# Reordering of the weight-preparation prologue across the DMA, ScalarE, VectorE and TensorE streams, with the second chunk's D roll brought forward

A Trainium2 kernel in raw Bass, reviewed for correctness before it was run.

## The reference

~~~python
import numpy as np
import jax
import jax.numpy as jnp
def _softmax(x, axis=-1):
    return jax.nn.softmax(x, axis=axis)
def _gelu(x):
    return jax.nn.gelu(x, approximate=True)
def _silu(x):
    return jax.nn.silu(x)
def _sigmoid(x):
    return jax.nn.sigmoid(x)
def _layernorm(x, axis=-1, eps=1e-05):
    m = jnp.mean(x, axis=axis, keepdims=True)
    v = jnp.var(x, axis=axis, keepdims=True)
    return (x - m) / jnp.sqrt(v + eps)
def _scatter_add(tgt, idx, src, axis=0):
    return tgt.at[idx].add(src)
def _segment_sum(src, seg, n):
    return jax.ops.segment_sum(src, seg, n)
kernel_name = 'mk_rec_standalone_d1_rec_r8_e3acd2'
def setup_inputs(seed: int=0):
    np.random.seed(seed)
    _w = jnp.asarray
    def _rec_inputs():
        import jax
        import jax.numpy as jnp
        _rk = jax.random.key(seed)
        r_x0 = -0.000292821 + 1.00034 * jax.random.normal(jax.random.fold_in(_rk, 1), (512, 32, 64), jnp.float32)
        return r_x0
    r_x0 = _rec_inputs()
    def _L0_rec_setup():
        import jax, jax.numpy as jnp
        import numpy as np
        BATCH, FIELD, EMB = (256, 32, 64)
        LAYER_SIZES = [64, 64, 64]
        OUT_DIM = 1
        FINAL_DIM = sum(LAYER_SIZES)
        def _cin_layer(W, b, xk, x0):
            return jnp.einsum('ohm,bhd,bmd->bod', W, xk, x0) + b[None, :, None]
        key = jax.random.key(seed)
        ks = jax.random.split(key, 10)
        inp = {'x0': jax.random.normal(ks[0], (BATCH, FIELD, EMB), dtype=jnp.float32), 'W1': jax.random.normal(ks[1], (LAYER_SIZES[0], FIELD, FIELD), dtype=jnp.float32) * 0.05, 'b1': jax.random.normal(ks[2], (LAYER_SIZES[0],), dtype=jnp.float32) * 0.05, 'W2': jax.random.normal(ks[3], (LAYER_SIZES[1], LAYER_SIZES[0], FIELD), dtype=jnp.float32) * 0.05, 'b2': jax.random.normal(ks[4], (LAYER_SIZES[1],), dtype=jnp.float32) * 0.05, 'W3': jax.random.normal(ks[5], (LAYER_SIZES[2], LAYER_SIZES[1], FIELD), dtype=jnp.float32) * 0.05, 'b3': jax.random.normal(ks[6], (LAYER_SIZES[2],), dtype=jnp.float32) * 0.05, 'W_out': jax.random.normal(ks[7], (FINAL_DIM, OUT_DIM), dtype=jnp.float32) * 0.05, 'b_out': jax.random.normal(ks[8], (OUT_DIM,), dtype=jnp.float32) * 0.05}
        return inp
    _L0_rec_all = _L0_rec_setup()
    _L0_rec_in = {k: v for k, v in _L0_rec_all.items() if k in ('W1', 'b1', 'W2', 'b2', 'W3', 'b3', 'W_out', 'b_out')}
    del _L0_rec_all
    return {'r_x0': r_x0, 'L0_rec_W1': _L0_rec_in['W1'], 'L0_rec_b1': _L0_rec_in['b1'], 'L0_rec_W2': _L0_rec_in['W2'], 'L0_rec_b2': _L0_rec_in['b2'], 'L0_rec_W3': _L0_rec_in['W3'], 'L0_rec_b3': _L0_rec_in['b3'], 'L0_rec_W_out': _L0_rec_in['W_out'], 'L0_rec_b_out': _L0_rec_in['b_out']}
def reference(r_x0, L0_rec_W1, L0_rec_b1, L0_rec_W2, L0_rec_b2, L0_rec_W3, L0_rec_b3, L0_rec_W_out, L0_rec_b_out):
    import jax
    import jax.numpy as jnp
    def _L0_rec_ref(x0, W1, b1, W2, b2, W3, b3, W_out, b_out):
        import jax, jax.numpy as jnp
        import numpy as np
        BATCH, FIELD, EMB = (256, 32, 64)
        LAYER_SIZES = [64, 64, 64]
        OUT_DIM = 1
        FINAL_DIM = sum(LAYER_SIZES)
        def _cin_layer(W, b, xk, x0):
            return jnp.einsum('ohm,bhd,bmd->bod', W, xk, x0) + b[None, :, None]
        h1 = _cin_layer(W1, b1, x0, x0)
        h2 = _cin_layer(W2, b2, h1, x0)
        h3 = _cin_layer(W3, b3, h2, x0)
        stacked = jnp.concatenate([h1, h2, h3], axis=1)
        pooled = stacked.sum(axis=2)
        return pooled @ W_out + b_out
    y = _L0_rec_ref(r_x0, L0_rec_W1, L0_rec_b1, L0_rec_W2, L0_rec_b2, L0_rec_W3, L0_rec_b3, L0_rec_W_out, L0_rec_b_out)
    return y
_drawn_inputs = setup_inputs
def setup_inputs(seed=0):
    import zlib
    import numpy as np
    out = dict(_drawn_inputs(seed))
    spreads = {}
    factors = {'L0_rec_b2': 6.441}
    for name, (base, spread) in spreads.items():
        noise = np.random.default_rng([zlib.crc32(name.encode()), seed]).standard_normal(out[name].shape)
        drawn = base * np.exp(spread * noise) if base else spread * noise
        out[name] = jnp.asarray(drawn.astype(out[name].dtype))
    for name, factor in factors.items():
        out[name] = (out[name] * factor).astype(out[name].dtype)
    return out
~~~

## The kernel before

This version passed the check below.

~~~python
from contextlib import ExitStack
import numpy as np
import concourse.bass as bass
from concourse import mybir
F32 = mybir.dt.float32
F32R = mybir.dt.float32r
ALU = mybir.AluOpType
ACT = mybir.ActivationFunctionType
AX_X = mybir.AxisListType.X
P = 128
FIELDS = 32
UNITS = 64
QUADS = P // FIELDS
ROLLS = ((1, 2, 3, 4), (6, 9, 11, 14), (12, 13, 15, 16))
B, C, D = range(3)
AB, AC, DD, BC = range(4)
TILES = 4
PRODUCTS = (AB, AC, BC)
TURN = {t: n + 1 for n, t in enumerate(PRODUCTS)}
HI_TURN = {DD: 1, AB: 2, AC: 3, BC: 4}
BANK = 512
def constants():
    row, col = np.arange(P)[:, None], np.arange(P)[None, :]
    own = row % FIELDS == col % FIELDS
    rolled_c, rolled_d = (row % FIELDS == (col % FIELDS + np.array(ROLLS[i])[col // FIELDS]) % FIELDS for i in (C, D))
    is_x = row < 2 * FIELDS
    rolls = np.concatenate([is_x & rolled_c, is_x & (own | rolled_d)], 1)
    excess = -1.0 * (col >= 2 * FIELDS) * (own | rolled_d.T)
    turns = np.concatenate([np.eye(P), np.eye(P) / 2, excess], 1)
    g = np.arange(QUADS)[None, :]
    half = row // UNITS
    picks = [(g // 2 == s) & (g % 2 == half) for s in range(2)] + [row // FIELDS == g]
    return turns.astype(np.float32), rolls.astype(np.float32), np.concatenate(picks, 1).astype(np.float32)
def build(nc, x, W1, b1, W2, b2, W3, b3, W_out, b_out, turns_in, rolls_in, picks_in, y):
    BATCH, _, EMB = x.shape
    BJ = 16
    COLS = BJ * EMB
    HALVES = COLS // BANK
    GRANULES = BATCH // (QUADS * BJ)
    CHUNKS = GRANULES * QUADS
    MM = FIELDS * FIELDS
    HOM = UNITS * FIELDS
    PAIRS = QUADS // 2
    KINDS = 4
    with ExitStack() as ctx:
        def sb(name, shape, dt=F32):
            return ctx.enter_context(nc.sbuf_tensor(name, shape, dt))
        def sem(name):
            return ctx.enter_context(nc.semaphore(name))
        acc = ctx.enter_context(nc.psum_tensor("acc", [P, 4, BANK], F32))
        rolled = ctx.enter_context(nc.psum_tensor("rolled", [P, 2, HALVES, BANK], F32))
        x_all = sb("x_all", [P, GRANULES * COLS])
        x_rep = sb("x_rep", [P, QUADS, COLS])
        b_rep = sb("b_rep", [P, QUADS, COLS])
        parts = sb("parts", [P, KINDS, COLS])
        stack = sb("stack", [P, QUADS, COLS], F32R)
        z = sb("z", [P, TILES, COLS])
        z_hi = sb("z_hi", [P, 2, TILES, COLS], F32R)
        z_lo = sb("z_lo", [P, 2, TILES, COLS], F32R)
        late = sb("late", [P, 4, COLS])
        hq = late[:, 0:2, :]
        q_sb = late[:, 2:4, :]
        hq_sum = sb("hq_sum", [P, 2, GRANULES * BJ])
        x_sum = sb("x_sum", [P, GRANULES * BJ])
        turns = sb("turns", [P, 3, P])
        eye, eye_half, excess = (turns[:, i, :] for i in range(3))
        rolls = sb("rolls", [P, 2, P], F32R)
        picks = sb("picks", [P, 3, QUADS])
        cols = sb("cols", [P, 8])
        w3_col = sb("w3_col", [P, 1])
        v_w2 = sb("v_w2", [UNITS, FIELDS + 1])
        v_rep = sb("v_rep", [UNITS, QUADS, FIELDS])
        low = sb("low", [P, KINDS, FIELDS])
        w_hi = sb("w_hi", [P, TILES, P], F32R)
        w_lo = sb("w_lo", [P, TILES, P], F32R)
        w_dd = sb("w_dd", [P, P])
        low_hi = sb("low_hi", [P, P], F32R)
        low_lo = sb("low_lo", [P, P], F32R)
        beta = sb("beta", [P, 1])
        beta_pick = sb("beta_pick", [P, QUADS])
        b23 = sb("b23", [P, P])
        w23 = sb("w23", [P, QUADS])
        y_sb = sb("y_sb", [P, QUADS])
        DIAG = 2 * FIELDS + 1
        setup = x_all[:, 3 * COLS:]
        wg = setup[:, 0:FIELDS * DIAG]
        w2_sb = setup[0:UNITS, 2 * MM:4 * MM]
        w3_sb = setup[UNITS:P, 2 * MM:4 * MM]
        sym = setup[:, 4 * MM:4 * MM + TILES * P].rearrange("p (t k m) -> p t k m", k=QUADS, m=FIELDS)
        BC0, BC1 = ROLLS[C][0] - ROLLS[B][0], ROLLS[C][3] - ROLLS[B][3]
        sym_bc = setup[:, 4 * MM + TILES * P:4 * MM + TILES * P + (BC1 - BC0 + 1) * 2 * FIELDS].rearrange(
            "p (k m) -> p k m", m=2 * FIELDS)
        rolls_f = parts[:, 3, 0:2 * P]
        wgt = late[:].rearrange("p a b -> p (a b)")[:, 0:FIELDS * DIAG]
        def rows64(t):
            return t[:, 0:2 * MM].rearrange("p (m c) -> p m c", c=2 * FIELDS)
        def diagonals(t):
            return t.rearrange("p (m c) -> p c m", c=DIAG)
        w3_in, w2_in, w1_in, consts_in = sem("w3_in"), sem("w2_in"), sem("w1_in"), sem("consts_in")
        w3_col_in, w2_col_in, cols_late_in, rolls_read, low_zero = sem("w3_col_in"), sem("w2_col_in"), sem("cols_late_in"), sem("rolls_read"), sem("low_zero")
        v_done, v_copied, g_done, g_copied = sem("v_done"), sem("v_copied"), sem("g_done"), sem("g_copied")
        wg_doubled, wgt_done, sym_done, low_done = (
            sem("wg_doubled"), sem("wgt_done"), sem("sym_done"), sem("low_done"))
        table_in, half_done = sem("table_in"), sem("half_done")
        dd_turned, dd_copied, turned, low_turned = sem("dd_turned"), sem("dd_copied"), sem("turned"), sem("low_turned")
        hi_done, weights_ready, rolls_ready = sem("hi_done"), sem("weights_ready"), sem("rolls_ready")
        x_in = sem("x_in")
        x_hi_done, x_lo_done = sem("x_hi_done"), sem("x_lo_done")
        sq_done, sq_hi_done, sq_lo_done = sem("sq_done"), sem("sq_hi_done"), sem("sq_lo_done")
        stack_in = [sem(f"stack_in{g}") for g in range(QUADS)]
        first_in = [sem(f"first_in{p}") for p in range(PAIRS)]
        rep_in = [sem(f"rep_in{p}") for p in range(PAIRS)]
        b_in = [sem(f"b_in{p}") for p in range(PAIRS)]
        early_first_in, early_rep_in, early_b_in, early_b_rest_in = (
            sem("early_first_in"), sem("early_rep_in"), sem("early_b_in"), sem("early_b_rest_in"))
        def rep_count(G, p):
            return 16 * ((QUADS - 1) * (G + 1) - (p == 0))
        c_rolled, d_rolled, squared, z_done = sem("c_rolled"), sem("d_rolled"), sem("squared"), sem("z_done")
        hi_ready, lo_ready, square_lo_ready, z_used = (
            sem("hi_ready"), sem("lo_ready"), sem("square_lo_ready"), sem("z_used"))
        stack_used, q_ready, hq_done, summed, x_summed = (
            sem("stack_used"), sem("q_ready"), sem("hq_done"), sem("summed"), sem("x_summed"))
        beta_ready, tail_ready, y_done, y_ready, y_out = (
            sem("beta_ready"), sem("tail_ready"), sem("y_done"), sem("y_ready"), sem("y_out"))
        def over_granules(engine, body):
            body(0, True, False)
            with engine.Fori(1, GRANULES - 1) as G:
                body(G, False, False)
            body(GRANULES - 1, False, True)
        G_BANKS, G_FIELDS = 4, FIELDS // 4
        g_psum = acc[UNITS:P, :, 0:G_FIELDS * (FIELDS + 1)].rearrange("p a (b c) -> p a b c", c=FIELDS + 1)
        def x_cols(G):
            return x_all[:, bass.ds(G * COLS, COLS)]
        block = ctx.enter_context(nc.Block())
        @block.sync
        def _(sp):
            x_dram = x.rearrange("(G j g) m d -> G (g m) j d", j=BJ, g=QUADS)
            def load_x(G):
                sp.dma_start(x_cols(G).rearrange("p (j d) -> p j d", d=EMB),
                             x_dram[bass.ds(G, 1)].rearrange("o p j d -> (o p) j d")).then_inc(x_in, 16)
            sp.dma_start(w3_sb, W3.rearrange("o h m -> o (h m)")).then_inc(w3_in, 16)
            load_x(0)
            sp.dma_start(rolls_f, rolls_in).then_inc(rolls_read, 16)
            def first_quadrant(G, p, first):
                if not first:
                    sp.wait_ge(z_done, len(PRODUCTS) * (QUADS * (G - 1) + 2 * p + 1) + TURN[AC])
                    sp.nop(nofuse=True)
                for g in (2 * p, 2 * p + 1):
                    sp.dma_start(x_rep[0:FIELDS, g, :],
                                 x_all[FIELDS * g:FIELDS * (g + 1), bass.ds(G * COLS, COLS)]).then_inc(first_in[p], 16)
            def other_quadrants(G, p):
                sp.wait_ge(first_in[p], 32 * (G + 1))
                sp.nop(nofuse=True)
                pair = slice(2 * p, 2 * p + 2)
                for k in range(1, QUADS):
                    sp.dma_start(x_rep[FIELDS * k:FIELDS * (k + 1), pair, :], x_rep[0:FIELDS, pair, :]).then_inc(rep_in[p], 16)
            def b_tiles(G, p, first):
                if not first:
                    sp.wait_ge(z_done, len(PRODUCTS) * (QUADS * (G - 1) + 2 * p + 2))
                    sp.nop(nofuse=True)
                sp.wait_ge(rep_in[p], rep_count(G, p))
                sp.nop(nofuse=True)
                pair = slice(2 * p, 2 * p + 2)
                for k, roll in enumerate(ROLLS[B]):
                    sp.dma_start(b_rep[FIELDS * k:FIELDS * (k + 1), pair, :],
                                 x_rep[roll:roll + FIELDS, pair, :]).then_inc(b_in[p], 16)
            def stack_kinds(G, g, first, kinds=range(KINDS)):
                if not first:
                    sp.wait_ge(stack_used, QUADS * (G - 1) + g + 1)
                    sp.nop(nofuse=True)
                for k in kinds:
                    if g == 0:
                        sp.wait_ge((x_hi_done, x_lo_done, sq_hi_done, sq_lo_done)[k], G + 1)
                        sp.nop(nofuse=True)
                    sp.dma_start(stack[FIELDS * k:FIELDS * (k + 1), g, :].bitcast(F32),
                                 parts[FIELDS * g:FIELDS * (g + 1), k, :]).then_inc(stack_in[g], 16)
            def first_pair():
                sp.wait_ge(x_in, 16)
                for k in range(2):
                    sp.dma_start(x_rep[FIELDS * k:FIELDS * (k + 1), 0, :], x_all[0:FIELDS, 0:COLS]).then_inc(early_first_in, 16)
                stack_kinds(0, 0, True, range(3))
                sp.wait_ge(early_first_in, 32)
                for k in range(2):
                    roll = ROLLS[B][k]
                    sp.dma_start(b_rep[FIELDS * k:FIELDS * (k + 1), 0, :], x_rep[roll:roll + FIELDS, 0, :]).then_inc(early_b_in, 16)
                stack_kinds(0, 0, True, range(3, KINDS))
                sp.dma_start(rows64(wg)[0:UNITS, :, 0:FIELDS], W1).then_inc(w1_in, 16)
                sp.dma_start(turns[:].rearrange("p t c -> p (t c)"), turns_in).then_inc(consts_in, 16)
                for k in range(QUADS):
                    sp.dma_start(x_rep[FIELDS * k:FIELDS * (k + 1), 1, :], x_all[FIELDS:2 * FIELDS, 0:COLS]
                                 ).then_inc(first_in[0] if k < 2 else rep_in[0], 16)
                sp.wait_ge(first_in[0], 32)
                for k, roll in enumerate(ROLLS[B]):
                    sp.dma_start(b_rep[FIELDS * k:FIELDS * (k + 1), 1, :], x_rep[roll:roll + FIELDS, 1, :]).then_inc(b_in[0], 16)
            def granule(G, first, last):
                if first:
                    first_pair()
                else:
                    other_quadrants(G, 0)
                    b_tiles(G, 0, first)
                    stack_kinds(G, 0, first)
                if not last:
                    load_x(G + 1)
                stack_kinds(G, 1, first)
                first_quadrant(G, 1, first)
                stack_kinds(G, 2, first)
                other_quadrants(G, 1)
                stack_kinds(G, 3, first)
                b_tiles(G, 1, first)
                if not last:
                    sp.wait_ge(x_in, 16 * (G + 2))
                    sp.nop(nofuse=True)
                    first_quadrant(G + 1, 0, False)
            over_granules(sp, granule)
            sp.wait_ge(y_ready, 1)
            sp.dma_start(y.rearrange("(p g) o -> p (g o)", g=QUADS), y_sb[:]).then_inc(y_out, 16)
            sp.wait_ge(y_out, 16)
        @block.gpsimd
        def _(pool):
            pool.dma_start(picks[:].rearrange("p a b -> p (a b)"), picks_in).then_inc(cols_late_in, 16)
            pool.dma_start(cols[0:UNITS, 3:4], b2.rearrange("(p o) -> p o", o=1)).then_inc(cols_late_in, 16)
            pool.dma_start(cols[UNITS:P, 3:4], b3.rearrange("(p o) -> p o", o=1)).then_inc(cols_late_in, 16)
            pool.dma_start(cols[:, 4:5], W_out[UNITS:3 * UNITS, :]).then_inc(cols_late_in, 16)
            pool.dma_start(cols[:, 5:6], b_out.rearrange("(p o) -> p o", o=1).to_broadcast((P, 1))).then_inc(cols_late_in, 16)
            pool.dma_start(cols[0:UNITS, 0:1], b1.rearrange("(p o) -> p o", o=1)).then_inc(cols_late_in, 16)
            pool.dma_start(cols[UNITS:P, 0:1], W_out[0:UNITS, :]).then_inc(cols_late_in, 16)
            pool.wait_ge(x_in, 16)
            for k in range(2, QUADS):
                pool.dma_start(x_rep[FIELDS * k:FIELDS * (k + 1), 0, :], x_all[0:FIELDS, 0:COLS]).then_inc(early_rep_in, 16)
            pool.wait_ge(early_first_in, 32)
            for k in range(2, QUADS):
                roll = ROLLS[B][k]
                pool.dma_start(b_rep[FIELDS * k:FIELDS * (k + 1), 0, :], x_rep[roll:roll + FIELDS, 0, :]
                               ).then_inc(early_b_rest_in, 16)
            def lows(c, s, first):
                for t in PRODUCTS:
                    pool.wait_ge(hi_ready, TILES * c + HI_TURN[t])
                    if not first:
                        pool.wait_ge(z_used, TILES * (c - 2) + t + 1)
                    nc.gpsimd.tensor_tensor(z_lo[:, s, t, :], z[:, t, :], z_hi[:, s, t, :].bitcast(F32),
                                            ALU.subtract).then_inc(lo_ready, 1)
            def granule(G, first, last):
                for g in range(QUADS):
                    lows(QUADS * G + g, g % 2, first and g < 2)
            over_granules(pool, granule)
        @block.scalar
        def _(act):
            act.dma_start(w3_col[UNITS:P, :], W_out[2 * UNITS:3 * UNITS, :]).then_inc(w3_col_in, 16)
            act.dma_start(v_w2[:, FIELDS:FIELDS + 1], W_out[UNITS:2 * UNITS, :]).then_inc(w2_col_in, 16)
            act.dma_start(w2_sb, W2.rearrange("o h m -> o (h m)")).then_inc(w2_in, 16)
            def x_high(G, first):
                act.wait_ge(x_in, 16 * G + 16)
                if not first:
                    for g in range(QUADS):
                        act.wait_ge(stack_in[g], 16 * KINDS * G)
                act.nop(nofuse=True)
                nc.scalar.activation(parts[:, 0, :].bitcast(F32R), x_cols(G), ACT.Copy).then_inc(x_hi_done, 1)
            def square_high(G):
                nc.scalar.activation(parts[:, 2, :].bitcast(F32R), x_cols(G), ACT.Square).then_inc(sq_hi_done, 1)
            def square_full(G):
                nc.scalar.activation(parts[:, 3, :], x_cols(G), ACT.Square).then_inc(sq_done, 1)
            def highs(c, s, t, first):
                act.wait_ge(z_done, len(PRODUCTS) * c + TURN[t])
                if not first:
                    act.wait_ge(z_used, TILES * (c - 2) + t + 1)
                nc.scalar.activation(z_hi[:, s, t, :], z[:, t, :], ACT.Copy).then_inc(hi_ready, 1)
            def squares(c, s, first):
                act.wait_ge(d_rolled, c + 1)
                if not first:
                    act.wait_ge(z_used, TILES * (c - 2) + DD + 1)
                d = rolled[:, 1, :, :].rearrange("p a b -> p (a b)")
                nc.scalar.activation(z_hi[:, s, DD, :], d, ACT.Square).then_inc(hi_ready, 1)
                if s or not first:
                    act.wait_ge(square_lo_ready, c)
                nc.scalar.activation(z[:, DD, :], d, ACT.Square).then_inc(squared, 1)
            def q_out(c, s, first):
                act.wait_ge(z_used, TILES * (c + 1))
                if not first:
                    act.wait_ge(hq_done, c - 1)
                nc.scalar.activation(q_sb[0:UNITS, s, :], acc[UNITS:P, 2 * s:2 * s + 2, :].rearrange("p a b -> p (a b)"),
                                     ACT.Identity, bias=cols[UNITS:P, 0:1]).then_inc(q_ready, 1)
            act.wait_ge(low_zero, 1)
            nc.scalar.activation(low[0:UNITS, 2:4, :], low[0:UNITS, 0:2, :], ACT.Square).then_inc(table_in, 1)
            x_high(0, True)
            act.wait_ge(rolls_ready, 1)
            square_high(0)
            square_full(0)
            squares(0, 0, True)
            highs(0, 0, AB, True)
            for part in range(2):
                act.wait_ge(g_done, part + 1)
                nc.scalar.activation(
                    rows64(wg)[UNITS:P, 16 * part:16 * (part + 1), 0:FIELDS].rearrange("p (a b) c -> p a b c", a=2),
                    g_psum[:, 2 * part:2 * part + 2, :, 0:FIELDS], ACT.Copy).then_inc(g_copied, 1)
                if part == 0:
                    highs(0, 0, AC, True)
            act.wait_ge(g_copied, 2)
            act.wait_ge(w1_in, 16)
            nc.scalar.activation(rows64(wgt)[:, :, FIELDS:FIELDS + FIELDS // 2],
                                 rows64(wg)[:, 0:FIELDS // 2, 0:FIELDS].rearrange("p r m -> p m r"),
                                 ACT.Copy).then_inc(wgt_done, 1)
            highs(0, 0, BC, True)
            act.wait_ge(low_turned, 1)
            nc.scalar.activation(low_hi[:], acc[:, 3, 0:P], ACT.Copy).then_inc(hi_done, 1)
            act.wait_ge(turned, 1)
            nc.scalar.activation(w_hi[:].rearrange("p t c -> p (t c)"), acc[:, 2, :], ACT.Copy).then_inc(hi_done, 1)
            act.wait_ge(cols_late_in, 7 * 16)
            def granule(G, first, last):
                for g in range(QUADS):
                    c = QUADS * G + g
                    if last and g == QUADS - 1:
                        continue
                    squares(c + 1, (g + 1) % 2, first and g == 0)
                    highs(c + 1, (g + 1) % 2, AB, first and g == 0)
                    if g == 0 and not last:
                        x_high(G + 1, False)
                    highs(c + 1, (g + 1) % 2, AC, first and g == 0)
                    if g == 0 and not last:
                        square_high(G + 1)
                    q_out(c, g % 2, first and g < 2)
                    highs(c + 1, (g + 1) % 2, BC, first and g == 0)
                    if g == 0 and not last:
                        square_full(G + 1)
            over_granules(act, granule)
            for h in range(HALVES):
                act.wait_ge(half_done, h + 1)
                nc.scalar.activation(q_sb[0:UNITS, 1, h * BANK:(h + 1) * BANK], acc[UNITS:P, 2 + h, :],
                                     ACT.Identity, bias=cols[UNITS:P, 0:1]).then_inc(q_ready, 1)
        @block.vector
        def _(dve):
            def x_low(G):
                dve.wait_ge(x_hi_done, G + 1)
                nc.vector.tensor_tensor(parts[:, 1, :].bitcast(F32R), x_cols(G), parts[:, 0, :],
                                        ALU.subtract).then_inc(x_lo_done, 1)
            def sq_low(G):
                dve.wait_ge(sq_done, G + 1)
                nc.vector.tensor_tensor(parts[:, 3, :].bitcast(F32R), parts[:, 3, :], parts[:, 2, :],
                                        ALU.subtract).then_inc(sq_lo_done, 1)
            def sum_x(G):
                dve.wait_ge(x_in, 16 * G + 16)
                nc.vector.tensor_reduce(x_sum[:, bass.ds(G * BJ, BJ)], x_cols(G).rearrange("p (j d) -> p j d", d=EMB),
                                        AX_X, ALU.add).then_inc(x_summed, 1)
            def monomials(c, G, g, t, first):
                if t == AB and first:
                    dve.wait_ge(early_first_in, 32)
                    dve.wait_ge(early_rep_in, 32)
                    dve.wait_ge(early_b_in, 32)
                    dve.wait_ge(early_b_rest_in, 32)
                elif t == AB:
                    dve.wait_ge(rep_in[g // 2], rep_count(G, g // 2))
                    dve.wait_ge(b_in[g // 2], 16 * QUADS * (G + 1))
                if t == AC:
                    dve.wait_ge(c_rolled, c + 1)
                if not first:
                    dve.wait_ge(lo_ready, len(PRODUCTS) * (c - 1) + TURN[t])
                a, b = x_rep[:, g, :], b_rep[:, g, :]
                one, other = (a, b) if t == AB else (rolled[:, 0, :, :].rearrange("p a b -> p (a b)"), a if t == AC else b)
                nc.vector.tensor_tensor(z[:, t, :], one, other, ALU.mult).then_inc(z_done, 1)
            def square_low(c, s, first):
                dve.wait_ge(squared, c + 1)
                if not first:
                    dve.wait_ge(z_used, TILES * (c - 2) + DD + 1)
                nc.vector.tensor_tensor(z_lo[:, s, DD, :], z[:, DD, :], z_hi[:, s, DD, :].bitcast(F32),
                                        ALU.subtract).then_inc(square_lo_ready, 1)
            def h_times_q(c, s, G, pair_slot, slot_taken):
                dve.wait_ge(q_ready, c + 1)
                if slot_taken:
                    dve.wait_ge(summed, 2 * G + pair_slot - 1)
                nc.vector.scalar_tensor_tensor(
                    out=hq[UNITS * s:UNITS * (s + 1), pair_slot, :],
                    in0=acc[0:UNITS, 2 * s:2 * s + 2, :].rearrange("p a b -> p (a b)"), scalar=cols[0:UNITS, 0:1],
                    in1=q_sb[0:UNITS, s, :], op0=ALU.add, op1=ALU.mult).then_inc(hq_done, 1)
            def sum_hq(G, pair_slot):
                dve.wait_ge(hq_done, QUADS * G + 2 * pair_slot + 2)
                nc.vector.tensor_reduce(hq_sum[:, pair_slot, bass.ds(G * BJ, BJ)],
                                        hq[:, pair_slot, :].rearrange("p (j d) -> p j d", d=EMB),
                                        AX_X, ALU.add).then_inc(summed, 1)
            nc.vector.memset(low[0:UNITS, 0:2, :], 0.0).then_inc(low_zero, 1)
            dve.wait_ge(rolls_read, 16)
            nc.vector.tensor_copy(rolls[:].rearrange("p t c -> p (t c)"), rolls_f).then_inc(rolls_ready, 1)
            x_low(0)
            sq_low(0)
            dve.wait_ge(v_done, 1)
            nc.vector.tensor_copy(v_w2[:, 0:FIELDS], acc[0:UNITS, 0, 0:FIELDS]).then_inc(v_copied, 1)
            nc.vector.tensor_copy(v_rep[:], acc[0:UNITS, 0, 0:FIELDS].unsqueeze(1).to_broadcast((UNITS, QUADS, FIELDS))
                                  ).then_inc(v_copied, 1)
            monomials(0, 0, 0, AB, True)
            monomials(0, 0, 0, AC, True)
            monomials(0, 0, 0, BC, True)
            dve.wait_ge(g_copied, 2)
            for k in range(2):
                nc.vector.tensor_copy(low[UNITS:P, k, :].rearrange("p (a b) -> p a b", a=G_BANKS),
                                      g_psum[:, :, :, FIELDS]).then_inc(low_done, 1)
            dve.wait_ge(w1_in, 16)
            nc.vector.tensor_copy(rows64(wg)[:, :, FIELDS:FIELDS + FIELDS // 2],
                                  rows64(wg)[:, :, 0:FIELDS // 2]).then_inc(wg_doubled, 1)
            nc.vector.tensor_copy(rows64(wgt)[:, :, 0:FIELDS],
                                  rows64(wg)[:, :, 0:FIELDS].rearrange("p r m -> p m r")).then_inc(wg_doubled, 1)
            dve.wait_ge(wg_doubled, 2)
            dve.wait_ge(wgt_done, 1)
            w_k, wt_k = diagonals(wg), diagonals(wgt)
            def both_orders(to, pick):
                nc.vector.tensor_tensor(to, pick(w_k), pick(wt_k), ALU.add).then_inc(sym_done, 1)
            both_orders(sym[:, DD, 0:2, :], lambda w: w[:, 12:14, :])
            both_orders(sym[:, DD, 2:3, :], lambda w: w[:, 15:16, :])
            nc.vector.tensor_copy(sym[:, DD, 3:4, :], w_k[:, 16:17, :]).then_inc(sym_done, 1)
            dve.wait_ge(table_in, 1)
            nc.vector.tensor_copy(low[:, 2:4, :], w_k[:, 0:1, :].to_broadcast((P, 2, FIELDS))).then_inc(low_done, 1)
            for side in range(2):
                both_orders(sym_bc[:, :, FIELDS * side:FIELDS * (side + 1)], lambda w: w[:, BC0:BC1 + 1, :])
            both_orders(sym[:, AB, :, :], lambda w: w[:, 1:5, :])
            both_orders(sym[:, AC, :, :].rearrange("p (a k) m -> p a k m", a=2),
                        lambda w: w[:, 6:16, :].rearrange("p (a k) m -> p a k m", a=2)[:, :, 0:4:3, :])
            dve.wait_ge(dd_turned, 1)
            nc.vector.tensor_copy(w_dd[:], acc[:, 1, 0:P]).then_inc(dd_copied, 1)
            dve.wait_ge(sym_done, 3 + 2)
            for j in range(QUADS):
                b = ROLLS[B][j]
                nc.vector.tensor_copy(sym[:, BC, j, :], sym_bc[:, ROLLS[C][j] - b - BC0, b:b + FIELDS]).then_inc(sym_done, 1)
            monomials(1, 0, 1, AB, False)
            square_low(0, 0, True)
            dve.wait_ge(hi_done, 1)
            nc.vector.tensor_tensor(low_lo[:], acc[:, 3, 0:P], low_hi[:].bitcast(F32), ALU.subtract).then_inc(weights_ready, 1)
            dve.wait_ge(hi_done, 2)
            nc.vector.tensor_tensor(w_lo[:].rearrange("p t c -> p (t c)"), acc[:, 2, :],
                                    w_hi[:].bitcast(F32).rearrange("p t c -> p (t c)"), ALU.subtract).then_inc(weights_ready, 1)
            nc.vector.tensor_copy(beta[:], acc[:, 3, 2 * P:2 * P + 1]).then_inc(beta_ready, 1)
            dve.wait_ge(beta_ready, 1)
            dve.wait_ge(cols_late_in, 7 * 16)
            nc.vector.tensor_scalar(beta_pick[:], picks[:, 2, :], beta[:, 0:1], None, ALU.mult).then_inc(tail_ready, 1)
            nc.vector.tensor_copy(b23[:], cols[:, 3:4].to_broadcast((P, P))).then_inc(tail_ready, 1)
            nc.vector.tensor_scalar(w23[:], cols[:, 4:5].to_broadcast((P, QUADS)), float(EMB), None, ALU.mult).then_inc(tail_ready, 1)
            def granule(G, first, last):
                for g in range(QUADS):
                    c = QUADS * G + g
                    nG, ng = (G, g + 1) if g < QUADS - 1 else (G + 1, 0)
                    more = not (last and g == QUADS - 1)
                    if more and not (first and g == 0):
                        monomials(c + 1, nG, ng, AB, False)
                    if more:
                        monomials(c + 1, nG, ng, AC, False)
                    if not (first and g == 0):
                        h_times_q(c - 1, (g + 1) % 2, G if g else G - 1, ((g + 3) % 4) // 2, g % 2 == 1 and not first)
                    if more:
                        monomials(c + 1, nG, ng, BC, False)
                    if more:
                        square_low(c + 1, (g + 1) % 2, first and g == 0)
                    if g == 0 and not last:
                        x_low(G + 1)
                    if g == 1 and not last:
                        sq_low(G + 1)
                    if g == 0 and not first:
                        sum_hq(G - 1, 1)
                    if g == 3:
                        sum_hq(G, 0)
                    if g == 2:
                        sum_x(G)
            over_granules(dve, granule)
            for h in range(HALVES):
                cut = slice(h * BANK, (h + 1) * BANK)
                dve.wait_ge(q_ready, CHUNKS + h)
                if h == 0:
                    dve.wait_ge(summed, 2 * GRANULES - 1)
                nc.vector.scalar_tensor_tensor(
                    out=hq[UNITS:P, 1, cut], in0=acc[0:UNITS, 2 + h, :], scalar=cols[0:UNITS, 0:1],
                    in1=q_sb[0:UNITS, 1, cut], op0=ALU.add, op1=ALU.mult).then_inc(hq_done, 1)
                dve.wait_ge(hq_done, CHUNKS + h)
                at = (GRANULES - 1) * BJ + h * BJ // HALVES
                nc.vector.tensor_reduce(hq_sum[:, 1, at:at + BJ // HALVES], hq[:, 1, cut].rearrange("p (j d) -> p j d", d=EMB),
                                        AX_X, ALU.add).then_inc(summed, 1)
            dve.wait_ge(y_done, 1)
            nc.vector.tensor_scalar(y_sb[:], rolled[:, 1, 0, 0:QUADS], cols[:, 5:6], None, ALU.add).then_inc(y_ready, 1)
        @block.tensor
        def _(pe):
            pe.wait_ge(w3_in, 16)
            pe.wait_ge(w3_col_in, 16)
            w3_v = w3_sb.rearrange("p (h m) -> p m h", m=FIELDS)
            w2_v = w2_sb.rearrange("p (h m) -> p m h", m=FIELDS)
            for m in range(FIELDS):
                mm = nc.tensor.matmul(acc[0:UNITS, 0, m:m + 1], w3_v[:, m, :], w3_col[UNITS:P, :], start=True, stop=True)
            mm.then_inc(v_done, 1)
            def g_and_l(fields):
                for m in fields:
                    at = (m % G_FIELDS) * (FIELDS + 1)
                    mm = nc.tensor.matmul(acc[UNITS:P, m // G_FIELDS, at:at + FIELDS + 1], w2_v[:, m, :], v_w2[:],
                                          start=True, stop=True)
                return mm
            def roll(c, G, g, i, first):
                if i == D:
                    pe.wait_ge(stack_in[g], 16 * KINDS * (G + 1))
                if not first:
                    if i == C:
                        pe.wait_ge(z_done, len(PRODUCTS) * c)
                    else:
                        pe.wait_ge(squared, c)
                for h in range(HALVES):
                    mm = nc.tensor.matmul(rolled[:, i - C, h, :], rolls[:, i - C, :],
                                          stack[:, g, h * BANK:(h + 1) * BANK], start=True, stop=True)
                mm.then_inc(c_rolled if i == C else d_rolled, 1)
            pe.wait_ge(w2_in, 16)
            pe.wait_ge(w2_col_in, 16)
            pe.wait_ge(v_copied, 2)
            g_and_l(range(0, 16)).then_inc(g_done, 1)
            g_and_l(range(16, 24))
            pe.wait_ge(rolls_ready, 1)
            roll(0, 0, 0, D, True)
            g_and_l(range(24, 32)).then_inc(g_done, 1)
            roll(0, 0, 0, C, True)
            pe.wait_ge(consts_in, 16)
            def turn(to, t):
                return nc.tensor.matmul(to, sym[:, t, :, :].rearrange("p k m -> p (k m)"), eye_half if t == DD else eye,
                                        start=True, stop=True)
            pe.wait_ge(sym_done, 3)
            turn(acc[:, 1, 0:P], DD).then_inc(dd_turned, 1)
            pe.wait_ge(low_zero, 1)
            pe.wait_ge(low_done, 3)
            pe.wait_ge(cols_late_in, 7 * 16)
            nc.tensor.matmul(acc[:, 3, 2 * P:2 * P + 1], v_rep[:].rearrange("p g m -> p (g m)"), cols[0:UNITS, 3:4],
                             start=True, stop=True)
            nc.tensor.matmul(acc[:, 3, 0:P], low[:].rearrange("p k m -> p (k m)"), eye, start=True, stop=False)
            pe.wait_ge(dd_copied, 1)
            nc.tensor.matmul(acc[:, 3, 0:P], excess, w_dd[:], start=False, stop=True).then_inc(low_turned, 1)
            pe.wait_ge(sym_done, 7 + QUADS)
            for t in range(TILES):
                mm = turn(acc[:, 2, t * P:(t + 1) * P], t)
            mm.then_inc(turned, 1)
            pe.wait_ge(weights_ready, 1)
            def lo_wait(c, t):
                if t == DD:
                    pe.wait_ge(square_lo_ready, c + 1)
                else:
                    pe.wait_ge(lo_ready, len(PRODUCTS) * c + TURN[t])
            def by_halves(c, g, s, out):
                pe.wait_ge(hq_done, c - 1)
                for h in range(HALVES):
                    cut = slice(h * BANK, (h + 1) * BANK)
                    nc.tensor.matmul(out(h), low_hi[:], stack[:, g, cut], start=True, stop=False)
                    nc.tensor.matmul(out(h), low_lo[:], stack[:, g, cut], start=False, stop=False)
                    for t in range(TILES):
                        if h == 0:
                            pe.wait_ge(hi_ready, TILES * c + HI_TURN[t])
                        nc.tensor.matmul(out(h), w_hi[:, t, :], z_hi[:, s, t, cut], start=False, stop=False)
                        nc.tensor.matmul(out(h), w_lo[:, t, :], z_hi[:, s, t, cut], start=False, stop=False)
                        if h == 0:
                            lo_wait(c, t)
                        mm = nc.tensor.matmul(out(h), w_hi[:, t, :], z_lo[:, s, t, cut], start=False, stop=t == TILES - 1)
                    mm.then_inc(half_done, 1)
            def granule(G, first, last):
                for g in range(QUADS):
                    c, s = QUADS * G + g, g % 2
                    nG, ng = (G, g + 1) if g < QUADS - 1 else (G + 1, 0)
                    def out(h):
                        return acc[:, 2 * s + h, :]
                    if last and g == QUADS - 1:
                        by_halves(c, g, s, out)
                        continue
                    if not (first and g < 2):
                        pe.wait_ge(hq_done, c - 1)
                    for h in range(HALVES):
                        cut = stack[:, g, h * BANK:(h + 1) * BANK]
                        nc.tensor.matmul(out(h), low_hi[:], cut, start=True, stop=False)
                        mm = nc.tensor.matmul(out(h), low_lo[:], cut, start=False, stop=False)
                    mm.then_inc(stack_used, 1)
                    roll(c + 1, nG, ng, D, False)
                    if first and g == 0:
                        pe.wait_ge(weights_ready, 2)
                        pe.wait_ge(beta_ready, 1)
                    for t in range(TILES):
                        if t == AC:
                            roll(c + 1, nG, ng, C, False)
                        end = t == TILES - 1
                        pe.wait_ge(hi_ready, TILES * c + HI_TURN[t])
                        for h in range(HALVES):
                            cut = z_hi[:, s, t, h * BANK:(h + 1) * BANK]
                            nc.tensor.matmul(out(h), w_hi[:, t, :], cut, start=False, stop=False)
                            nc.tensor.matmul(out(h), w_lo[:, t, :], cut, start=False, stop=False)
                        lo_wait(c, t)
                        for h in range(HALVES):
                            mm = nc.tensor.matmul(out(h), w_hi[:, t, :], z_lo[:, s, t, h * BANK:(h + 1) * BANK],
                                                  start=False, stop=end)
                        mm.then_inc(z_used, 1)
            over_granules(pe, granule)
            pe.wait_ge(tail_ready, 3)
            pe.wait_ge(x_summed, GRANULES)
            out = rolled[:, 1, 0, 0:QUADS]
            nc.tensor.matmul(out, b23[:], w23[:], start=True, stop=False)
            nc.tensor.matmul(out, x_sum[:], beta_pick[:], start=False, stop=False)
            pe.wait_ge(summed, 2 * GRANULES - 1)
            nc.tensor.matmul(out, hq_sum[:, 0, :], picks[:, 0, :], start=False, stop=False)
            pe.wait_ge(summed, 2 * GRANULES + 1)
            nc.tensor.matmul(out, hq_sum[:, 1, :], picks[:, 1, :], start=False, stop=True).then_inc(y_done, 1)
def kernel(r_x0, L0_rec_W1, L0_rec_b1, L0_rec_W2, L0_rec_b2, L0_rec_W3, L0_rec_b3, L0_rec_W_out, L0_rec_b_out):
    import concourse.bacc as bacc
    from concourse.bass_utils import run_bass_kernel_spmd
    names = ["x", "W1", "b1", "W2", "b2", "W3", "b3", "W_out", "b_out"]
    given = [r_x0, L0_rec_W1, L0_rec_b1, L0_rec_W2, L0_rec_b2, L0_rec_W3, L0_rec_b3, L0_rec_W_out, L0_rec_b_out]
    arrays = {n: np.ascontiguousarray(a) for n, a in zip(names, given)}
    arrays["turns_in"], arrays["rolls_in"], arrays["picks_in"] = constants()
    nc = bacc.Bacc("TRN2", target_bir_lowering=False, num_devices=1)
    args = [nc.dram_tensor(n, a.shape, mybir.dt.from_np(a.dtype), kind="ExternalInput").ap() for n, a in arrays.items()]
    y = nc.dram_tensor("y", (arrays["x"].shape[0], 1), F32, kind="ExternalOutput").ap()
    build(nc, *args, y)
    result = run_bass_kernel_spmd(nc, [arrays], core_ids=[0])
    return result.results[0]["y"]
~~~

## The change

The change shortens the prologue of a three-layer CIN kernel. The stack tile for chunk 1 is loaded earlier so that TensorE can do that chunk's D roll while the weights are still being symmetrised. Three of the four weight tiles are turned as soon as their operands exist. Work on the first chunk that is not urgent (the BC monomials, the full square, the BC rounding) moves behind the weight chain on ScalarE and VectorE.

~~~diff
--- before.py
+++ after.py
@@ -184,12 +184,13 @@
                     roll = ROLLS[B][k]
                     sp.dma_start(b_rep[FIELDS * k:FIELDS * (k + 1), 0, :], x_rep[roll:roll + FIELDS, 0, :]).then_inc(early_b_in, 16)
                 stack_kinds(0, 0, True, range(3, KINDS))
                 sp.dma_start(rows64(wg)[0:UNITS, :, 0:FIELDS], W1).then_inc(w1_in, 16)
-                sp.dma_start(turns[:].rearrange("p t c -> p (t c)"), turns_in).then_inc(consts_in, 16)
+                stack_kinds(0, 1, True)
                 for k in range(QUADS):
                     sp.dma_start(x_rep[FIELDS * k:FIELDS * (k + 1), 1, :], x_all[FIELDS:2 * FIELDS, 0:COLS]
                                  ).then_inc(first_in[0] if k < 2 else rep_in[0], 16)
+                sp.dma_start(turns[:].rearrange("p t c -> p (t c)"), turns_in).then_inc(consts_in, 16)
                 sp.wait_ge(first_in[0], 32)
                 for k, roll in enumerate(ROLLS[B]):
                     sp.dma_start(b_rep[FIELDS * k:FIELDS * (k + 1), 1, :], x_rep[roll:roll + FIELDS, 1, :]).then_inc(b_in[0], 16)
             def granule(G, first, last):
@@ -200,9 +201,10 @@
                     b_tiles(G, 0, first)
                     stack_kinds(G, 0, first)
                 if not last:
                     load_x(G + 1)
-                stack_kinds(G, 1, first)
+                if not first:
+                    stack_kinds(G, 1, first)
                 first_quadrant(G, 1, first)
                 stack_kinds(G, 2, first)
                 other_quadrants(G, 1)
                 stack_kinds(G, 3, first)
@@ -263,17 +265,19 @@
                 act.wait_ge(z_done, len(PRODUCTS) * c + TURN[t])
                 if not first:
                     act.wait_ge(z_used, TILES * (c - 2) + t + 1)
                 nc.scalar.activation(z_hi[:, s, t, :], z[:, t, :], ACT.Copy).then_inc(hi_ready, 1)
-            def squares(c, s, first):
+            def dd_rounded(c, s, first):
                 act.wait_ge(d_rolled, c + 1)
                 if not first:
                     act.wait_ge(z_used, TILES * (c - 2) + DD + 1)
-                d = rolled[:, 1, :, :].rearrange("p a b -> p (a b)")
-                nc.scalar.activation(z_hi[:, s, DD, :], d, ACT.Square).then_inc(hi_ready, 1)
-                if s or not first:
+                nc.scalar.activation(z_hi[:, s, DD, :], rolled[:, 1, :, :].rearrange("p a b -> p (a b)"),
+                                     ACT.Square).then_inc(hi_ready, 1)
+            def dd_full(c, first):
+                if not first:
                     act.wait_ge(square_lo_ready, c)
-                nc.scalar.activation(z[:, DD, :], d, ACT.Square).then_inc(squared, 1)
+                nc.scalar.activation(z[:, DD, :], rolled[:, 1, :, :].rearrange("p a b -> p (a b)"),
+                                     ACT.Square).then_inc(squared, 1)
             def q_out(c, s, first):
                 act.wait_ge(z_used, TILES * (c + 1))
                 if not first:
                     act.wait_ge(hq_done, c - 1)
@@ -284,34 +288,37 @@
             x_high(0, True)
             act.wait_ge(rolls_ready, 1)
             square_high(0)
             square_full(0)
-            squares(0, 0, True)
-            highs(0, 0, AB, True)
-            for part in range(2):
+            def g_out(part):
                 act.wait_ge(g_done, part + 1)
                 nc.scalar.activation(
                     rows64(wg)[UNITS:P, 16 * part:16 * (part + 1), 0:FIELDS].rearrange("p (a b) c -> p a b c", a=2),
                     g_psum[:, 2 * part:2 * part + 2, :, 0:FIELDS], ACT.Copy).then_inc(g_copied, 1)
-                if part == 0:
-                    highs(0, 0, AC, True)
+            g_out(0)
+            dd_rounded(0, 0, True)
+            highs(0, 0, AB, True)
+            g_out(1)
             act.wait_ge(g_copied, 2)
             act.wait_ge(w1_in, 16)
             nc.scalar.activation(rows64(wgt)[:, :, FIELDS:FIELDS + FIELDS // 2],
                                  rows64(wg)[:, 0:FIELDS // 2, 0:FIELDS].rearrange("p r m -> p m r"),
                                  ACT.Copy).then_inc(wgt_done, 1)
-            highs(0, 0, BC, True)
+            dd_full(0, True)
+            highs(0, 0, AC, True)
             act.wait_ge(low_turned, 1)
             nc.scalar.activation(low_hi[:], acc[:, 3, 0:P], ACT.Copy).then_inc(hi_done, 1)
             act.wait_ge(turned, 1)
             nc.scalar.activation(w_hi[:].rearrange("p t c -> p (t c)"), acc[:, 2, :], ACT.Copy).then_inc(hi_done, 1)
+            highs(0, 0, BC, True)
             act.wait_ge(cols_late_in, 7 * 16)
             def granule(G, first, last):
                 for g in range(QUADS):
                     c = QUADS * G + g
                     if last and g == QUADS - 1:
                         continue
-                    squares(c + 1, (g + 1) % 2, first and g == 0)
+                    dd_rounded(c + 1, (g + 1) % 2, first and g == 0)
+                    dd_full(c + 1, False)
                     highs(c + 1, (g + 1) % 2, AB, first and g == 0)
                     if g == 0 and not last:
                         x_high(G + 1, False)
                     highs(c + 1, (g + 1) % 2, AC, first and g == 0)
@@ -385,9 +392,8 @@
             nc.vector.tensor_copy(v_rep[:], acc[0:UNITS, 0, 0:FIELDS].unsqueeze(1).to_broadcast((UNITS, QUADS, FIELDS))
                                   ).then_inc(v_copied, 1)
             monomials(0, 0, 0, AB, True)
             monomials(0, 0, 0, AC, True)
-            monomials(0, 0, 0, BC, True)
             dve.wait_ge(g_copied, 2)
             for k in range(2):
                 nc.vector.tensor_copy(low[UNITS:P, k, :].rearrange("p (a b) -> p a b", a=G_BANKS),
                                       g_psum[:, :, :, FIELDS]).then_inc(low_done, 1)
@@ -405,26 +411,27 @@
             both_orders(sym[:, DD, 2:3, :], lambda w: w[:, 15:16, :])
             nc.vector.tensor_copy(sym[:, DD, 3:4, :], w_k[:, 16:17, :]).then_inc(sym_done, 1)
             dve.wait_ge(table_in, 1)
             nc.vector.tensor_copy(low[:, 2:4, :], w_k[:, 0:1, :].to_broadcast((P, 2, FIELDS))).then_inc(low_done, 1)
-            for side in range(2):
-                both_orders(sym_bc[:, :, FIELDS * side:FIELDS * (side + 1)], lambda w: w[:, BC0:BC1 + 1, :])
             both_orders(sym[:, AB, :, :], lambda w: w[:, 1:5, :])
             both_orders(sym[:, AC, :, :].rearrange("p (a k) m -> p a k m", a=2),
                         lambda w: w[:, 6:16, :].rearrange("p (a k) m -> p a k m", a=2)[:, :, 0:4:3, :])
+            for side in range(2):
+                both_orders(sym_bc[:, :, FIELDS * side:FIELDS * (side + 1)], lambda w: w[:, BC0:BC1 + 1, :])
             dve.wait_ge(dd_turned, 1)
             nc.vector.tensor_copy(w_dd[:], acc[:, 1, 0:P]).then_inc(dd_copied, 1)
-            dve.wait_ge(sym_done, 3 + 2)
+            dve.wait_ge(sym_done, 3 + 4)
             for j in range(QUADS):
                 b = ROLLS[B][j]
                 nc.vector.tensor_copy(sym[:, BC, j, :], sym_bc[:, ROLLS[C][j] - b - BC0, b:b + FIELDS]).then_inc(sym_done, 1)
-            monomials(1, 0, 1, AB, False)
-            square_low(0, 0, True)
+            monomials(0, 0, 0, BC, True)
             dve.wait_ge(hi_done, 1)
             nc.vector.tensor_tensor(low_lo[:], acc[:, 3, 0:P], low_hi[:].bitcast(F32), ALU.subtract).then_inc(weights_ready, 1)
             dve.wait_ge(hi_done, 2)
             nc.vector.tensor_tensor(w_lo[:].rearrange("p t c -> p (t c)"), acc[:, 2, :],
                                     w_hi[:].bitcast(F32).rearrange("p t c -> p (t c)"), ALU.subtract).then_inc(weights_ready, 1)
+            square_low(0, 0, True)
+            monomials(1, 0, 1, AB, False)
             nc.vector.tensor_copy(beta[:], acc[:, 3, 2 * P:2 * P + 1]).then_inc(beta_ready, 1)
             dve.wait_ge(beta_ready, 1)
             dve.wait_ge(cols_late_in, 7 * 16)
             nc.vector.tensor_scalar(beta_pick[:], picks[:, 2, :], beta[:, 0:1], None, ALU.mult).then_inc(tail_ready, 1)
@@ -505,14 +512,18 @@
             pe.wait_ge(rolls_ready, 1)
             roll(0, 0, 0, D, True)
             g_and_l(range(24, 32)).then_inc(g_done, 1)
             roll(0, 0, 0, C, True)
+            roll(1, 0, 1, D, False)
             pe.wait_ge(consts_in, 16)
             def turn(to, t):
                 return nc.tensor.matmul(to, sym[:, t, :, :].rearrange("p k m -> p (k m)"), eye_half if t == DD else eye,
                                         start=True, stop=True)
             pe.wait_ge(sym_done, 3)
             turn(acc[:, 1, 0:P], DD).then_inc(dd_turned, 1)
+            for t, ready in ((DD, 3), (AB, 4), (AC, 5)):
+                pe.wait_ge(sym_done, ready)
+                turn(acc[:, 2, t * P:(t + 1) * P], t)
             pe.wait_ge(low_zero, 1)
             pe.wait_ge(low_done, 3)
             pe.wait_ge(cols_late_in, 7 * 16)
             nc.tensor.matmul(acc[:, 3, 2 * P:2 * P + 1], v_rep[:].rearrange("p g m -> p (g m)"), cols[0:UNITS, 3:4],
@@ -520,11 +531,9 @@
             nc.tensor.matmul(acc[:, 3, 0:P], low[:].rearrange("p k m -> p (k m)"), eye, start=True, stop=False)
             pe.wait_ge(dd_copied, 1)
             nc.tensor.matmul(acc[:, 3, 0:P], excess, w_dd[:], start=False, stop=True).then_inc(low_turned, 1)
             pe.wait_ge(sym_done, 7 + QUADS)
-            for t in range(TILES):
-                mm = turn(acc[:, 2, t * P:(t + 1) * P], t)
-            mm.then_inc(turned, 1)
+            turn(acc[:, 2, BC * P:(BC + 1) * P], BC).then_inc(turned, 1)
             pe.wait_ge(weights_ready, 1)
             def lo_wait(c, t):
                 if t == DD:
                     pe.wait_ge(square_lo_ready, c + 1)
@@ -560,9 +569,10 @@
                         cut = stack[:, g, h * BANK:(h + 1) * BANK]
                         nc.tensor.matmul(out(h), low_hi[:], cut, start=True, stop=False)
                         mm = nc.tensor.matmul(out(h), low_lo[:], cut, start=False, stop=False)
                     mm.then_inc(stack_used, 1)
-                    roll(c + 1, nG, ng, D, False)
+                    if not (first and g == 0):
+                        roll(c + 1, nG, ng, D, False)
                     if first and g == 0:
                         pe.wait_ge(weights_ready, 2)
                         pe.wait_ge(beta_ready, 1)
                     for t in range(TILES):
~~~

## The check

The check is the build for the chip, then a run in the instruction-level simulator with its race detector on. The run must end, and the outputs must be finite and agree with the reference within bounds. The ways it can end:

A. it passes
B. a data race: two accesses to the same memory (SBUF, PSUM or DRAM) that nothing orders, a PSUM bank conflict among them
C. a semaphore race: a wait that different increments can meet, or an increment or clear that is not ordered with a wait and can change what the wait sees
D. deadlock or hang: instructions wait on each other for ever, whether the build finds the cycle, the simulator stops, or the run times out
E. NaN or inf turns up in an output or on the way
F. wrong values: finite, but they differ from the reference by more than the check allows
G. a read of memory that was never written or still holds another tile's data, or an access out of bounds
H. the build refuses the kernel: no space, an operand or instruction that the hardware rules do not allow, or a check of the builder such as low-precision accumulation
I. the chip stops the program with an error

## The review, before the run

Sizes: GRANULES = 8, CHUNKS = 32. `acc` is four banks and `rolled` is four banks.

**Early turns into acc bank 2 (least trusted).** `turn(acc[:, 2, t * P:(t + 1) * P], t)` now runs after `sym_done` 3, 4 and 5, before PE waits on `low_done`. Bank 2 still holds part of `g_psum` on partitions 64–127.
- Its readers are ACT's `g_out(1)` and VectorE's two `low[UNITS:P, k, :]` copies.
- VectorE waits `g_copied` 2, makes those copies, and only then raises `sym_done`. So `sym_done` 3 covers both readers.
- The old DD turn into bank 1 relied on the same edge.
- Until `low_turned`, while PE writes banks 2 and 3, VectorE reads only bank 1 of `acc`, for `w_dd`. ACT reads bank 2 only after `turned`, which now sits on the last turn, BC.
- Each turn is start and stop, so clearing the bank's written bits loses no partial sum. The open group in bank 3 has nothing of its own bank between its two matmuls.

**sym_done counts.** VectorE's order is DD 1–3, AB 4, AC 5, the `sym_bc` sides 6–7, the BC copies 8–11. PE waits 3, 4, 5 and then 11. VectorE waits `3 + 4` = 7 before it reads `sym_bc`. All match.

**Early roll(1, 0, 1, D, False).** It waits `stack_in[1]` 64 and `squared` 1.
- The four stack DMAs are issued after SP has waited on all four `parts` semaphores in `stack_kinds(0, 0, ...)`. The later call is skipped only for the first granule, so each granule still adds 64.
- `squared` 1 comes from `dd_full(0, True)`, which follows `dd_rounded(0, ...)` on ACT, so both reads of `rolled[:, 1]` precede the overwrite.
- `d_rolled` becomes 2, which `dd_rounded(1, ...)` waits for. PE's new guard skips the in-loop D roll only when `first and g == 0`, so there is one roll per chunk.

**Deadlock.**
- PE blocks on `squared` 1 after issuing both parts of G and `roll(0, C)`.
- Before `dd_full(0)`, ACT needs `g_done` 1–2, `d_rolled` 1, `z_done` 1 and `w1_in`. None depends on anything PE does after the block.
- VectorE's AC needs `c_rolled` 1, raised before the block.
- VectorE then waits `dd_turned`, with AB, AC and `sym_bc` already issued, so PE's waits for 4 and 5 are met.
- BC of chunk 0 (`z_done` 3) precedes VectorE's `hi_done` waits. ACT's `highs(0, 0, BC)` follows both `hi_done` increments. There is no cycle.
- `monomials(1, 0, 1, AB, False)` needs `lo_ready` 1, which Pool gives from `hi_ready` 2, long available. `beta` follows, and PE waits `beta_ready` before its products.

**Order-coded counters.** ACT still produces chunk 0 as DD, AB, AC, BC, matching `HI_TURN`. VectorE still produces AB, AC, BC, then chunk 1's AB, matching `TURN`. `dd_full(c + 1, False)` waits `square_lo_ready` c + 1, as the old `squares` did for every call inside the granules.

**Buffers held longer.**
- `rolled[:, 0]` is now read late by chunk 0's BC. `roll(1, C)` waits `z_done` 3.
- `z[:, DD]` is rewritten by `dd_full(1)` only after `square_lo_ready` 1, with `square_low(0)` now later on VectorE.
- `z[:, AB]` is rewritten only after `lo_ready` 1.
- Bank 3's beta column is read later. PE first rewrites bank 3 at g = 1, after `beta_ready`.
- `parts` is refilled by `x_high(1)` only after every `stack_in[g]` reaches 64.
- The setup overlay in `x_all` from column 3072 is reloaded first by `load_x(3)`, after `stack_used` and `z_done` counts that follow all prologue reads.
- `wgt` in `late` is read last by `sym_bc`. `q_out(0)` waits `z_used` 4, which needs `weights_ready` 2, raised later on VectorE.

**Other checks.** `g_out(0)` reads banks 0–1 while PE writes banks 2–3 or `rolled`. `consts_in` is issued later but with no new wait ahead of it, and PE waits for it before any turn. The new helpers keep shapes, dtypes and operand placement. Arithmetic is unchanged, so rounding is unchanged. No new read precedes its write.

Chances: A 92%, B 3%, C 1%, D 2%, E 0.3%, F 0.8%, G 0.4%, H 0.4%, I 0.1%.

Forecast: A.

## The result

The version passed the check.

## Which parts matter

Each of these was run through the same check:

- the change without its part at lines 188 to 204 (from `sp.dma_start(turns[:].rearrange("p t c -> p (t c)"), turns_in).then_in`) of the kernel before: passed the check
- the change without its part at lines 509 to 564 (from `pe.wait_ge(consts_in, 16)`) of the kernel before: passed the check

## Why

The run passed, so no unordered access, starved wait or wrong value showed up. What follows is why, place by place. The slips described were not run.

**Early turns into bank 2.** `turn(acc[:, 2, t * P:(t + 1) * P], t)` now runs for DD, AB and AC before `pe.wait_ge(low_done, 3)`. Bank 2 had held fields 16 to 23 of `g_psum` on partitions 64 to 127. ScalarE reads them in `g_out(1)`, and VectorE reads column `FIELDS` in the two `low[UNITS:P, k, :]` copies. VectorE waits `g_copied` 2, does those copies, and raises `sym_done` only later in its own stream. PE's wait for `sym_done` 3 therefore stands behind both readers. The kernel before already relied on this path for the DD turn into bank 1, which the same copies read. A turn placed before any `sym_done` wait could have overwritten G's column `FIELDS` before VectorE's copies had read it.

**Renumbered `sym_done`.** VectorE now raises DD as 1 to 3, AB as 4, AC as 5, the two `sym_bc` sides as 6 and 7, and the BC copies as 8 to 11. PE's pairs `((DD, 3), (AB, 4), (AC, 5))` fit that order. With the old order, 4 would have meant a `sym_bc` side, and PE could have read `sym[:, AB]` unwritten. Likewise `dve.wait_ge(sym_done, 3 + 4)` had to grow from `3 + 2`, because 5 no longer covers `sym_bc`.

**Early D roll.** `roll(1, 0, 1, D, False)` waits `stack_in[1]` at 64 and `squared` at 1. ScalarE raises `squared` in `dd_full(0, True)`, after `dd_rounded(0, 0, True)`, so both reads of `rolled[:, 1]` are over. The guard `if not (first and g == 0):` removes the loop's copy of this roll. Without the guard, `d_rolled` would run one ahead of the chunks, and later waits on it could pass early.

**No cycle.** In PE's order, the wait for `squared` 1 stands before every turn and before `low_turned`. In ScalarE's order, `dd_full(0, True)` stands before `act.wait_ge(low_turned, 1)`. Had it stood after, ScalarE would have waited for PE's `low_turned` while PE waited for ScalarE's `squared`. On VectorE, `monomials(0, 0, 0, BC, True)` stands before the `hi_done` waits, and `highs(0, 0, BC, True)` on ScalarE stands after both `hi_done` increments. No wait there points backwards.

**Earlier stack load.** `stack_kinds(0, 1, True)` carries no wait on `parts`, since only `g == 0` has one. It is safe because SP has already passed all four waits, the last in `stack_kinds(0, 0, True, range(3, KINDS))`. Placed ahead of that line, kind 3 could have been copied before `sq_low(0)` finished. `if not first:` keeps one load per granule, so `stack_in[1]` still gains 64 per granule.

**Left-out parts.** The change without its DMA part passed, and so did the change without its PE part at lines 509 to 564. So the DMA reordering is not needed for correctness. The moved ScalarE and VectorE work is also compatible with the old PE order.

What is not settled: the ScalarE and VectorE parts were not left out one at a time, and no run shows whether the prologue became faster.

## On a chip

The Trainium skill's PSUM page says that two engines in one bank and 32-partition quadrant at once raise an error and can return wrong data. The early turns into bank 2 thus rest on VectorE's later `sym_done` increment implying that its earlier copies are finished; the page's strict-FIFO queue supports this, but no chip run is shown. Accuracy of the float32r products on silicon and any time saved are likewise not shown.

## The review in hindsight

The forecast was right. The deciding step was taking the new bank-2 turns as the least trusted place and closing them with "So `sym_done` 3 covers both readers", after listing `g_out(1)` and the two `low` copies. The deadlock trace did the other half, by showing that what ScalarE needs before `dd_full(0)` is raised without any PE work behind the block.

One link was left unsaid. That step needs VectorE to complete in order, since `sym_done` is attached to later instructions than the PSUM reads. The review noted that the old bank-1 turn used the same edge, which was sound support because that version had passed. The run with the PE part left out, where PE's waits on `sym_done` are the old 3 and 11, also passed with the new VectorE order; the review had not considered that combination.

## What to carry to other kernels

When work that raises a counting semaphore is reordered, list the new number of each increment and check every wait on it, including the engine's waits on itself. When a PSUM write moves ahead of a wait, name every other engine's remaining read or write of that bank and find the edge that still orders each of them with the moved write. When an instruction is hoisted out of a loop, check that the loop's copy is skipped exactly once, and that whatever its wait needs comes before any wait on the hoisting engine's later output.
